# A change to a kernel

A Trainium2 kernel in raw Bass. Each change is traced through the code before it is run; then its result is given, and at the end why.

## The inputs

From the reference program:

~~~python
kernel_name = 'mk_metaformer_d4_conv_nhwc256_r4_afb31f'
~~~

The reference program's inputs, by name, type and shape:

~~~text
x: float32 [16, 16, 16, 64]
L0_conv_w1: float32 [64]
L0_conv_b1: float32 [1]
L0_conv_w2: float32 [64]
L0_conv_b2: float32 [1]
L0_conv_w3: float32 [64]
L0_conv_b3: float32 [1]
L0_ffn_attention_mask: float32 [8, 1, 1, 1024]
L0_ffn_wr: float32 [64, 1]
L0_ffn_br: float32 [1]
L0_ffn_w1: float32 [64, 256]
L0_ffn_b1: float32 [256]
L0_ffn_w2: float32 [256, 64]
L0_ffn_b2: float32 [64]
L1_conv_om_kernel: float32 [3, 3, 64, 27]
L1_conv_om_bias: float32 [27]
L1_conv_kernel: float32 [576, 64]
L1_conv_bias: float32 [64]
L1_ffn_gate_w: float32 [64, 8]
L1_ffn_gate_b: float32 [8]
L1_ffn_W1: float32 [8, 64, 128]
L1_ffn_b1: float32 [8, 128]
L1_ffn_W2: float32 [8, 128, 64]
L1_ffn_b2: float32 [8, 64]
L2_conv_W: float32 [64, 64]
L2_ffn_router_w: float32 [8, 64]
L2_ffn_w1: float32 [8, 64, 64]
L2_ffn_b1: float32 [8, 64]
L2_ffn_w2: float32 [8, 64, 64]
L2_ffn_b2: float32 [8, 64]
L3_conv_w: float32 [64, 64, 3, 3]
L3_conv_b: float32 [64]
L3_conv_u1: complex64 [64, 1, 1, 1]
L3_conv_u2: complex64 [1, 64, 1, 1]
L3_conv_u3: complex64 [1, 1, 3, 1]
L3_ffn_Wr: float32 [64, 8]
L3_ffn_br: float32 [8]
L3_ffn_ln_g: float32 [8, 64]
L3_ffn_ln_b: float32 [8, 64]
L3_ffn_W1: float32 [8, 64, 256]
L3_ffn_b1: float32 [8, 256]
L3_ffn_W2: float32 [8, 256, 64]
L3_ffn_b2: float32 [8, 64]
~~~

## The kernel

This version passes the check below. Parts that the changes do not touch are left out, as marked.

~~~python
from contextlib import ExitStack
import concourse.bass as bass
from concourse import mybir
F32 = mybir.dt.float32
F32R = mybir.dt.float32r
BF16 = mybir.dt.bfloat16
I32 = mybir.dt.int32
ALU = mybir.AluOpType
ACT = mybir.ActivationFunctionType
AX = mybir.AxisListType
P = 128
C = 64
IMG = 16
NT = 4
BLK = NT * P
PIX = IMG * IMG
E = 8
NB = 8
TAPS = 9
KEEP = PIX // 2 - 1
# ... lines 21 to 23 left out
EPS_C, EPS_T = 1e-6, 1e-5
EPS_OF = [EPS_C, EPS_T, EPS_C, EPS_T, EPS_C, EPS_T, EPS_C, EPS_T]
PADDED = (2, 6)
SPLIT0 = {0: 0, 1: 8, 2: 16, 3: 24, 5: 32, 6: 40, 7: 48}
# ... lines 28 to 34 stand in the diff
    ctx = ExitStack()
    with ctx:
        def sb(name, shape, dt=F32):
            return ctx.enter_context(nc.sbuf_tensor(name, shape, dt))
        def sem(name):
            return ctx.enter_context(nc.semaphore(name))
        banks = ctx.enter_context(nc.psum_tensor("banks", [P, 8, 512], F32))
        bank = [banks[:, i, :] for i in range(8)]
        X = sb("X", [P, NB * NT, C])
        V = [sb(f"V{u}", [P, NT, C]) for u in range(2)]
        XN = sb("XN", [P, NT, C])
        VT = [sb(f"VT{u}", [C, BLK]) for u in range(2)]
        VS = [sb(f"VS{u}", [P, BLK], F32R) for u in range(2)]
        region = sb("region", [P, 2 * NT * TAPS * C])
        scratch = sb("scratch", [P, 4096])
        def view(t, start, dims):
            size = 1
            for d in dims:
                size *= d
            ap = t[:, start:start + size]
            if len(dims) == 2:
                return ap.rearrange("p (a b) -> p a b", a=dims[0])
            return ap.rearrange("p (a b c) -> p a b c", a=dims[0], b=dims[1])
        VP = [sb(f"VP{u}", [P, 2, IMG + 2, IMG + 2], F32R) for u in range(2)]
        yt = sb("yt", [P, PIX])
# ... lines 60 to 65 left out
        ones = sb("ones", [P, PIX])
# ... lines 67 to 69 left out
        before = sb("before", [P, 2, PIX])
# ... lines 71 to 75 left out
        gcol = sb("gcol", [P, 4])
        rep_hi = sb("rep_hi", [P, 3, P], F32R)
        rep_lo = sb("rep_lo", [P, 3, P], F32R)
# ... lines 79 to 88 left out
        Ex = view(region, 0, (NT, PIX))
# ... lines 90 to 94 left out
        junk = sb("junk", [P, PIX])
# ... lines 96 to 98 left out
        wrow = sb("wrow", [P, BLK])
# ... lines 100 to 104 left out
        tmp = sb("tmp", [P, NT, C])
        OMK = view(scratch, 0, (TAPS, 3 * TAPS))
# ... lines 107 to 109 left out
        omt = sb("omt", [3 * TAPS, BLK])
        KC = view(scratch, 256, (TAPS, C))
# ... lines 112 to 120 left out
        HT = sb("HT", [HAT, 2, 2, BLK], BF16)
        XR = sb("XR", [P, 3, BLK])
        S = view(scratch, 0, (3, 2, BLK))
        Z = [view(region, u * NT * TAPS * C, (NT, TAPS * C)) for u in range(2)]
        Wg = {3: sb("Wg3", [P, E]), 5: sb("Wg5", [P, E]), 7: sb("Wg7", [C, E])}
        bg = {3: sb("bg3", [P, E]), 7: sb("bg7", [P, E])}
        W1 = {1: view(region, 0, (2, P)), 3: view(region, 256, (E, P)), 5: view(region, 1280, (E // 2, P)),
              7: view(region, 1792, (2 * E, P))}
# ... lines 129 to 136 left out
        hid = view(scratch, 0, (4, BLK))
# ... lines 138 to 145 left out
        cw = [sb(f"cw{u}", [P, NT, E]) for u in range(2)]
        cwT = sb("cwT", [E, BLK])
        prod = view(scratch, 4 * BLK, (NT, E, C))
# ... lines 149 to 158 stand in the diff
        Ki_lo = sb("Ki_lo", [P, TAPS, C], F32R)
        c6b = sb("c6b", [P, C])
        ct = sb("ct", [C, BLK])
# ... lines 162 to 176 left out
        bsq = sb("bsq", [C, 2])
# ... lines 178 to 198 left out
        vt_ready = sem("vt_ready")
# ... lines 200 to 210 left out
        block_done = sem("block_done")
        a_rows = sem("a_rows")
# ... lines 213 to 220 left out
        y_ready = sem("y_ready")
# ... lines 222 to 242 left out
        xr_psum = sem("xr_psum")
        xr_ready = sem("xr_ready")
        yr_psum = sem("yr_psum")
# ... lines 246 to 251 stand in the diff
        ch_req = sem("ch_req")
        ch_pe = sem("ch_pe")
        ch_act = sem("ch_act")
# ... lines 255 to 262 left out
        def bcast(ap, n):
            return row(ap).to_broadcast([n, ap.shape[0]])
        loads = [
# ... lines 266 to 276 left out
            (We[:], a["L2_conv_W"]),
# ... lines 278 to 290 left out
        for rows in (slice(0, C), slice(C, P)):
            loads += [
                (gcol[rows, 0:1], col(a["L0_conv_w1"])), (gcol[rows, 1:2], col(a["L0_conv_w2"])),
                (gcol[rows, 2:3], col(a["L0_conv_w3"])), (gcol[rows, 3:4], a["L0_ffn_wr"]),
# ... lines 295 to 303 left out
        def trips(eng, s, body):
            with eng.Fori(0, NB // 2 - 1) as i:
                body(i, s, s, 0)
            body(NB // 2 - 1, s, s + 1, NB)
# ... lines 308 to 318 left out
        def _(sp):
            for b in range(NB):
                sp.dma_start(X[:, NT * b:NT * b + NT, :], x_v[:, NT * b:NT * b + NT, :]).then_inc(x_loaded, 16)
# ... lines 322 to 324 left out
            with sp.Fori(0, NB) as b:
                sp.wait_ge(block_done, b + (7 * NB + 1 + CREDIT))
                sp.dma_start(out_v[:, bass.ds(b * NT, NT), :], X[:, bass.ds(b * NT, NT), :]).then_inc(stored, 16)
            sp.wait_ge(stored, 16 * NB)
        @block.gpsimd
        def _(pool):
            steps = [0]
            def link(ins):
                steps[0] += 1
                ins.then_inc(pool_step, 1)
                pool.wait_ge(pool_step, steps[0])
# ... lines 336 to 397 left out
            def seg1(n):
                d_step()
                products(dc[:, 0], 0)
                add(cs[:, 0], cp[:, 1, 0], cp[:, 0, 1])
                sub(cs[:, 1], cp[:, 0, 0], cp[:, 1, 1])
                sum3(dc[:, 1], cs[:].rearrange("p r (h w) -> p r h w", h=3))
                for r2 in range(2):
                    d2 = dc[:, 0].rearrange("p r (h w) -> p r h w", h=1).to_broadcast([P, 2, 3, 3])
                    ins = pool.tensor_tensor(cp4[:, r2], d2, over(dc[:, 1, r2], 2, 1), ALU.mult)
                link(ins)
                sub(qv[:, 0], cp[:, 0, 0], cp[:, 1, 1])
                add(qv[:, 1], cp[:, 0, 1], cp[:, 1, 0])
                pool.wait_ge(ch_act, n * 3 + 3)
                times_q(T1[:])
                add(cs[0:C, 0], cp[0:C, 0, 0], cp[0:C, 1, 1])
                sub(cs[0:C, 1], cp[0:C, 1, 0], cp[0:C, 0, 1])
                sum9(vb)
                mul(bsq[:], vb[:], vb[:])
                pool.nop().then_inc(ch_req, 1)
# ... lines 417 to 430 left out
            def seg2(n):
                pool.wait_ge(ch_act, n * 3 + 4)
# ... lines 433 to 441 left out
            def inverse(j, norm, scale):
                if scale is None:
                    link(pool.tensor_scalar(factor(11), norm, 1e-12, None, ALU.add))
                else:
                    link(pool.tensor_scalar(factor(11), norm, scale, 1e-12, ALU.mult, ALU.add))
                link(pool.tensor_tensor(factor(j), factor(11), minus1[:], ALU.pow))
            def seg3(n):
                pool.wait_ge(ch_act, n * 3 + 5)
# ... lines 450 to 462 left out
                pool.tensor_scalar(Mm[:].rearrange("p r k -> p (r k)"), msum[:, 0:2 * TAPS], factor(10), None, ALU.mult)
                pool.tensor_scalar(vc[:, 0], dc[:, 1, 0], factor(3), None, ALU.mult)
                pool.tensor_scalar(vc[:, 1], dc[:, 1, 1], factor(3), -1.0, ALU.mult, ALU.mult)
                link(pool.tensor_scalar(va[:], au[:], scl[0:C, 9:10], None, ALU.mult))
# ... lines 467 to 472 left out
            link(pool.tensor_scalar(vb[:, 1:2], vb[:, 1:2], -1.0, None, ALU.mult))
            link(pool.tensor_copy(vc[:], ubc[:].rearrange("p h r -> p r h")))
            pool.nop().then_inc(ch_req, 1)
            pool.wait_ge(ch_act, 2)
            link(pool.tensor_copy(Mm[:].rearrange("p r k -> p (r k)"), msum[:, 0:2 * TAPS]))
            rewind()
            def sigma():
# ... lines 480 to 484 left out
                pool.tensor_tensor(invsig[:], factor(0), factor(1), ALU.mult).then_inc(sig_ready, 1)
            def prep(b, s):
                if s == 8:
                    return
                pool.wait_ge(var_ready, b + (NB * s + 1))
                pool.tensor_tensor(rstd[:], vareps[:], neghalf[:], ALU.pow).then_inc(rstd_ready, 1)
                if s == 7:
                    pool.wait_ge(var2_ready, b + 1)
                    pool.tensor_tensor(rstd[:], vareps[:], neghalf[:], ALU.pow).then_inc(rstd2_ready, 1)
            def powers(m):
                pool.wait_ge(lg_ready, m + 1)
                pool.tensor_tensor(ex[:].rearrange("p t e -> p (t e)"), euler[:],
# ... lines 497 to 507 stand in the diff
                    elif not wrap:
# ... lines 509 to 517 stand in the diff
                prep(1, s)
# ... lines 519 to 525 stand in the diff
            def copy_turned(dst, ready):
                for h in range(2):
                    ins = act.activation(dst.rearrange("c (m h n) -> c m h n", m=2, h=2)[:, :, h, :],
                                         bank[6][h * C:(h + 1) * C, 0:2 * P].rearrange("c (m n) -> c m n", m=2), ACT.Copy)
                ins.then_inc(ready, 1)
            def pad(b, s, u):
                act.wait_ge(vt_ready, b + (NB * s + 1))
                act.activation(VP[u][:, :, 1:IMG + 1, 1:IMG + 1],
                               VS[u][:].rearrange("c (m y x) -> c m y x", m=2, y=IMG), ACT.Copy).then_inc(vp_ready, 1)
            def prep(b, s, u, padded=True):
                act.wait_ge(v_turned, b + (NB * s + 1 + CREDIT))
                if s in (4, 7):
                    copy_turned(VT[u][:], vt_ready)
                if s == 7:
                    act.wait_ge(xn_turned, b + 1)
                if s in SPLIT0:
                    copy_turned(VS[u][0:C], hi_ready)
                if s in PADDED and padded:
                    pad(b, s, u)
            def slot1(n):
                act.wait_ge(ch_pe, n * 3 + 3)
                act.activation(T1[:], bank[6][0:C, 256:256 + 2 * TAPS].rearrange("p (k r) -> p r k", r=2),
                               ACT.Copy).then_inc(ch_act, 1)
            def slot2(n):
                act.wait_ge(ch_pe, n * 3 + 4)
                v = bank[6][0:C, 256:256 + 2 * TAPS].rearrange("p (k r) -> p r k", r=2)
                act.activation(U[:, 0, :], v[:, 1, :], ACT.Copy, scale=-1.0)
                act.activation(U[:, 1:3, :], v, ACT.Copy).then_inc(ch_act, 1)
            def slot3(n):
                act.wait_ge(ch_pe, n * 3 + 5)
                act.activation(msum[:], bank[6][:, 280:280 + 2 * TAPS + 4], ACT.Copy).then_inc(ch_act, 1)
            def prep_ahead(i, u, s, s_next, wrap):
                if u == 0 and s_next < 8:
                    prep(i * 2 + 2 - wrap, s_next, 0)
                elif u == 1 and not wrap:
                    prep(i * 2 + 3, s, 1)
            def gate_stage(i, s, s_next, wrap):
                for u in range(2):
                    b = i * 2 + u
                    act.wait_ge(a_bias, b + 1)
                    for t in range(NT):
                        ins = act.activation(Ex[:, t, :], bank[2 * u][:, (t // 2) * PIX:(t // 2 + 1) * PIX], ACT.Exp,
# ... lines 568 to 579 stand in the diff
                act.wait_ge(h_psum, n + 1)
                act.wait_ge(l2_done, n + 1)
                slot = (u * per + c) % 4
                act.activation(hid[:, slot, :], bank[c % 2][:, :], func, bias=bias).then_inc(h_ready, 1)
            def topk_stage(i, s, s_next, wrap):
                for u in range(2):
                    for c in range(2):
                        hidden(i, u, s, c, ACT.Gelu_apprx_tanh, b1b[:, c:c + 1])
                    (slot1 if u == 0 else slot3)(i + STEP0[s])
                    if u == 0:
                        slot2(i + STEP0[s])
                    prep_ahead(i, u, s, s_next, wrap)
# ... lines 592 to 594 left out
            def hats_start(b):
# ... lines 596 to 598 left out
                act.activation(emask[:], om[:, :, 2 * TAPS:3 * TAPS], ACT.Exp, scale=-1.0).then_inc(emask_ready, 1)
            def hats_form(b, v):
# ... lines 601 to 604 left out
                act.activation(flat, flat, ACT.Relu, bias=1.0, scale=-1.0).then_inc(hat_made, 1)
# ... lines 606 to 613 left out
            def ht_out(g, slot, taps):
                act.wait_ge(ht_psum, g + 1)
                act.activation(HT[:, slot, 0:taps, :].rearrange("r k n -> r (k n)"),
                               bank[7][0:HAT, 0:taps * BLK // 2].bitcast(BF16), ACT.Copy).then_inc(ht_ready, 1)
# ... lines 618 to 621 left out
            def deform_start(s):
# ... lines 623 to 627 left out
                prep(1, s, 1)
# ... lines 629 to 637 left out
            def deform_stage(i, s, s_next, wrap):
                for u in range(2):
                    b = i * 2 + u
                    v = 1 - u
                    more = u == 0 or not wrap
# ... lines 643 to 648 left out
                    slot1(b + STEP0[s])
                    ht_out(g + 2, (5 * u + 2) % 2, 2)
                    xr_out(n + 3, 3)
                    if more:
# ... lines 653 to 657 left out
                    if more:
                        hats_part(hb, v, 0)
                        z_out(z + 1, v, 1)
                    if u == 0:
                        prep(i * 2 + 2 - wrap, s_next, 0, padded=False)
                    elif not wrap:
                        prep(i * 2 + 3, s, 1, padded=False)
                    xr_out(n + 6, 6)
                    if more:
# ... lines 667 to 669 left out
                    if more:
                        z_out(z + 2, v, 2)
                    slot2(b + STEP0[s])
# ... lines 673 to 675 left out
                    if more:
                        ht_out(g + 5, (5 * u + 5) % 2, 2)
                        z_out(z + 3, v, 3)
                    slot3(b + STEP0[s])
                    if more:
# ... lines 681 to 683 left out
                        offsets_out(b + 2)
                        hats_start(b + 2)
            def expert_stage(i, s, s_next, wrap):
# ... lines 687 to 707 stand in the diff
                    prep_ahead(i, u, s, s_next, wrap)
            act.preload_act_table(ACT.Exp)
            slot2(-1)
            act.wait_ge(ch_pe, 2)
            act.activation(msum[:, 0:2 * TAPS], bank[6][:, 280:280 + 2 * TAPS], ACT.Copy).then_inc(ch_act, 1)
            prep(0, 0, 0)
            prep(1, 0, 1)
            trips(act, 0, gate_stage)
            act.preload_act_table(ACT.Gelu_apprx_tanh)
            prep(1, 1, 1)
            trips(act, 1, topk_stage)
            act.preload_act_table(ACT.Exp)
            deform_start(2)
            trips(act, 2, deform_stage)
# ... lines 722 to 727 stand in the diff
            pe.sem_inc(v_turned, CREDIT)
            pe.sem_inc(l2_done, 4)
            pe.sem_inc(s_used, 3)
# ... lines 731 to 747 left out
            def contract(vec):
                m = bank[6][:, 280:280 + 2 * TAPS]
                pe.matmul(m, vec[:, 0:1].to_broadcast([C, P]), U[:, 0:2, :].rearrange("p r k -> p (r k)"),
                          start=True, stop=False)
                pe.matmul(m, vec[:, 1:2].to_broadcast([C, P]), U[:, 1:3, :].rearrange("p r k -> p (r k)"),
                          start=False, stop=True).then_inc(ch_pe, 1)
            def slot1(n):
                pe.wait_ge(ch_req, n * 3 + 1)
                pe.matmul(bank[6][:, 276:277], ones[0:C, 0:P], ones[0:C, 0:1], start=True, stop=True)
                times(lambda k: Ko[:, :, k], va)
            def slot2(n):
                pe.wait_ge(ch_act, n * 3 + 3)
                pe.wait_ge(ch_req, n * 3 + 2)
                pe.matmul(bank[6][:, 298:300], ones[0:C, 0:P], bsq[:], start=True, stop=True)
                times(lambda k: Ki[:, k, :], vb)
            def slot3(n):
                pe.wait_ge(ch_act, n * 3 + 4)
                pe.wait_ge(ch_req, n * 3 + 3)
                pe.matmul(bank[6][:, 300:302], ones[0:C, 0:P], asq[:], start=True, stop=True)
                contract(au)
# ... lines 768 to 770 left out
            pe.wait_ge(ch_act, 1)
            contract(va)
            pe.wait_ge(ch_act, 2)
            def turn_v(b, s, u):
                if s or not isinstance(b, int) or b:
                    pe.wait_ge(vt_ready, b + NB * s)
                if s == 7 and (not isinstance(b, int) or b):
                    pe.wait_ge(xt_ready, b)
                pe.wait_ge(v_ready, b + (NB * s + 1))
                for m in range(2):
                    ins = pe.transpose(bank[6][:, m * P:(m + 1) * P], V[u][:, 2 * m:2 * m + 2, :].rearrange("p t c -> p (t c)"),
                                       ident[:])
                ins.then_inc(v_turned, 1)
            def turn_xn(b, s, u):
                if s == 7:
                    pe.wait_ge(xn_ready, b + 1)
                    pe.wait_ge(vt_ready, b + (NB * s + 1))
# ... lines 788 to 791 left out
            def prep(b, s, u):
                turn_v(b, s, u)
                turn_xn(b, s, u)
            def prep_ahead(part, i, u, s, s_next, wrap):
                if u == 0 and s_next < 8:
                    part(i * 2 + 2 - wrap, s_next, 0)
                elif u == 1 and not wrap:
                    part(i * 2 + 3, s, 1)
            def exact(out, hi, lo, u):
                pe.matmul(out, hi, VS[u][:], start=True, stop=False)
# ... lines 802 to 825 stand in the diff
                    pe.wait_ge(vt_ready, b + (NB * s + 1))
                    pe.wait_ge(block_done, b + (NB * s + 1))
                    exact(bank[2 + u][:, :], rep_hi[:, 2, :], rep_lo[:, 2, :], u).then_inc(b_row, 1)
                    for c in range(2):
                        pe.wait_ge(h_ready, i * 4 + (2 * u + c + 1))
                        exact(bank[c][:, :], W1_hi[1][:, c, :], W1_lo[1][:, c, :], u).then_inc(h_psum, 1)
                    pe.wait_ge(vt_ready, b + (NB * s + 2))
                    (slot1 if u == 0 else slot3)(i + STEP0[s])
                    pe.wait_ge(h_ready, i * 4 + (2 * u + 2 + CREDIT))
# ... lines 835 to 840 left out
                    if u == 0:
                        slot2(i + STEP0[s])
                    pe.wait_ge(ch_act, i * 3 + (3 * STEP0[s] + 4 + u))
                    prep_ahead(prep, i, u, s, s_next, wrap)
# ... lines 845 to 913 left out
            def deform_stage(i, s, s_next, wrap):
                for u in range(2):
                    b = i * 2 + u
                    v = 1 - u
                    more = u == 0 or not wrap
# ... lines 919 to 921 left out
                    step = b + STEP0[s]
# ... lines 923 to 949 left out
                    pe.wait_ge(block_done, b + (NB * s + CREDIT))
# ... lines 951 to 969 left out
                    pe.wait_ge(ch_act, step * 3 + 3)
                    if u == 0:
                        prep(i * 2 + 2 - wrap, s_next, 0)
                    elif not wrap:
                        prep(i * 2 + 3, s, 1)
# ... lines 975 to 979 left out
                    if more:
                        z_next(2, 5)
                    pe.wait_ge(vt_ready, b + (NB * s + 3) if more else NB * s + NB + 1)
                    slot2(step)
# ... lines 984 to 987 left out
                    if more:
# ... lines 989 to 993 left out
                    slot3(step)
                    if more:
# ... lines 996 to 1010 left out
                    turn_output(bank[1][:, PIX:2 * PIX])
                    if not wrap:
                        turn_offsets()
            def logits(m, s, u):
                for t in range(NT):
                    v = VT[u][:, t * P:(t + 1) * P] if s == 7 else tokens(u, t)
                    ins = pe.matmul(bank[7][:, E * t:E * (t + 1)], v, Wg[s][:], start=True, stop=True)
                ins.then_inc(logits_ready, 1)
            def expert_start(s):
                logits(MOE0[s], s, 0)
                prep(1, s, 1)
            def expert_stage(i, s, s_next, wrap):
                per = MOE[s]
                for u in range(2):
                    b = i * 2 + u
                    m = b + MOE0[s]
                    more = u == 0 or not wrap
                    if more:
                        pe.wait_ge(vt_ready, b + (NB * s + 2))
# ... lines 1030 to 1035 stand in the diff
                        n = i * (2 * per) + (CHUNK0[s] + u * per + c)
                        pe.wait_ge(h_ready, n + 1)
                        exact(bank[c % 2][:, :], W1_hi[s][:, c, :], W1_lo[s][:, c, :], u).then_inc(h_psum, 1)
                    def second(c):
                        n = i * (2 * per) + (CHUNK0[s] + u * per + c)
                        pe.wait_ge(h_ready, n + 1 + CREDIT)
# ... lines 1042 to 1052 left out
                    for c in range(per):
                        if c + 1 < per:
                            first(c + 1)
                        if c == 0:
# ... lines 1057 to 1062 stand in the diff
                        second(c)
                        if c == BIAS_AT[s]:
                            pe.wait_ge(cwt_ready, m + 1)
                            pe.wait_ge(lg_ready, m + (2 if more else 1))
                            for t in range(NT):
# ... lines 1068 to 1100 stand in the diff
                    pe.wait_ge(vp_ready, b + (NB + 1))
                    pe.wait_ge(block_done, b + (NB * s + 1))
                    for k in range(TAPS):
# ... lines 1104 to 1106 left out
                    ins.then_inc(y_ready, 1)
                    prep_ahead(prep, i, u, s, s_next, wrap)
                    pe.wait_ge(yt_ready, b + (NB + 1))
                    pe.matmul(bank[2 + u][:, PIX:PIX + 1], ones[0:C, 0:P], ones[0:C, 0:1], start=True, stop=True)
# ... lines 1111 to 1113 left out
            prep(0, 0, 0)
            for s, stage in enumerate((gate_stage, topk_stage, deform_stage, expert_stage, attention_stage,
                                       expert_stage, conv_stage, expert_stage)):
                if s:
                    pe.wait_ge(block_done, NB * s + CREDIT)
                if s == 2:
# ... lines 1120 to 1125 stand in the diff
        @block.vector
        def _(vec):
            steps = [0]
# ... lines 1129 to 1133 left out
            def link(ins):
                mark(ins)
                settle()
# ... lines 1137 to 1141 left out
            vec.sem_inc(block_done, CREDIT)
            vec.sem_inc(h_ready, CREDIT)
# ... lines 1144 to 1148 left out
            for j, k in enumerate((0, 2, 3)):
                w = gcol[:, k:k + 1].to_broadcast([P, P])
                link(vec.tensor_copy(rep_hi[:, j, :], w))
                mark(vec.tensor_tensor(rep_lo[:, j, :], w, rep_hi[:, j, :].bitcast(F32), ALU.subtract))
# ... lines 1153 to 1200 left out
            def prep_norm(b, s, u):
                vec.wait_ge(rstd_ready, b + (NB * s + 1))
                vec.wait_ge(v_turned, b + (NB * s + 1))
# ... lines 1204 to 1207 left out
                if s == 7:
                    vec.wait_ge(v_ready, b + (NB * s + 1))
# ... lines 1210 to 1217 left out
            def prep_split(b, s, u):
                if s in SPLIT0:
# ... lines 1220 to 1224 left out
                    ins.then_inc(xt_ready if s == 7 else vt_ready, 1)
# ... lines 1226 to 1236 left out
            def xblock(b):
                return X[:, bass.ds(b * NT, NT), :]
            def gate_stage(i, s, s_next, wrap):
                for u in range(2):
                    b = i * 2 + u
                    rows = bank[2 * u][:, :].rearrange("p (m n) -> p m n", m=2)
                    vec.wait_ge(a_rows, b + 1)
# ... lines 1244 to 1265 left out
                    vec.tensor_tensor(feats[:], num[:], den[:], ALU.mult).then_inc(a_feat, 1)
# ... lines 1267 to 1272 left out
                    ins.then_inc(block_done, 1)
                    vec.wait_ge(block_done, b + (1 + CREDIT))
# ... lines 1275 to 1277 left out
            def topk_stage(i, s, s_next, wrap):
                for u in range(2):
# ... lines 1280 to 1305 left out
                    vec.tensor_tensor(xblock(b), XV[:], tmp[:], ALU.add).then_inc(block_done, 1)
                    ahead(prep_split, i, u, s, s_next, wrap)
                    rewind()
                    vec.wait_ge(block_done, b + (NB * s + 1 + CREDIT))
# ... lines 1310 to 1340 left out
            def products(n, k, p):
# ... lines 1342 to 1345 left out
                vec.tensor_tensor(S[:, k % 3], pair(p), xr, ALU.mult).then_inc(s_ready, 1)
# ... lines 1347 to 1356 left out
            def deform_stage(i, s, s_next, wrap):
                for u in range(2):
                    b = i * 2 + u
                    v = 1 - u
                    more = u == 0 or not wrap
# ... lines 1362 to 1389 left out
                    vec.tensor_scalar(yt[:], bank[1][:, 0:PIX], kcb[:], None, ALU.add).then_inc(yt_ready, 1)
                    vec.wait_ge(y_turned, b + 1)
                    vec.tensor_tensor(xblock(b), xblock(b), bank[1][:, PIX:2 * PIX].rearrange("p (t c) -> p t c", t=NT),
                                      ALU.add).then_inc(block_done, 1)
                    rewind()
                    vec.wait_ge(block_done, b + (NB * s + 1 + CREDIT))
            def wide(ap):
                return ap.rearrange("p (t o) -> p t o", o=1).to_broadcast([P, NT, E])
            def choose(m, s):
# ... lines 1399 to 1407 left out
                link(vec.scalar_tensor_tensor(sc[:], lg[:], 0.0, prio[:], ALU.is_equal, ALU.mult))
                link(vec.tensor_reduce(mx[:], sc[:], AX.X, ALU.max))
                link(vec.tensor_tensor(oh1[:], sc[:], wide(mx[:]), ALU.is_equal))
                link(vec.scalar_tensor_tensor(l2[:], oh1[:], -1e30, lg[:], ALU.mult, ALU.add))
                link(vec.tensor_reduce(mx[:], l2[:], AX.X, ALU.max))
                link(vec.tensor_tensor(oh2[:], l2[:], wide(mx[:]), ALU.is_equal))
                link(vec.tensor_tensor(sc[:], oh2[:], prio[:], ALU.mult))
                link(vec.tensor_reduce(mx[:], sc[:], AX.X, ALU.max))
                link(vec.tensor_tensor(oh2[:], sc[:], wide(mx[:]), ALU.is_equal))
                link(vec.tensor_tensor(oh1[:], oh1[:], oh2[:], ALU.add))
            def weigh(m, s, u):
                vec.wait_ge(ex_ready, m + 1)
                link(vec.tensor_reduce(zz[:], ex[:], AX.X, ALU.add))
                mark(vec.tensor_tensor(oh1[:], oh1[:], ex[:], ALU.mult))
                link(vec.reciprocal(zz[:], zz[:]))
                link(vec.tensor_tensor(cw[u][:], oh1[:], wide(zz[:]), ALU.mult))
                if s != 3:
                    link(vec.tensor_reduce(zz[:], cw[u][:], AX.X, ALU.add))
                    link(vec.tensor_scalar(zz[:], zz[:], 1e-12, None, ALU.max))
                    link(vec.reciprocal(zz[:], zz[:]))
                    link(vec.tensor_tensor(cw[u][:], cw[u][:], wide(zz[:]), ALU.mult))
# ... lines 1429 to 1436 left out
            def expert_stage(i, s, s_next, wrap):
                per = MOE[s]
                for u in range(2):
                    b = i * 2 + u
                    m = b + MOE0[s]
                    more = u == 0 or not wrap
                    ahead(prep_stats, i, u, s, s_next, wrap)
                    if more:
                        choose(m + 1, s)
                    if s == 5:
                        link(vec.tensor_tensor(XV[:], xblock(b), V[u][:], ALU.add))
                    ahead(prep_norm, i, u, s, s_next, wrap)
                    vec.wait_ge(b2_ready, m + 1)
                    link(vec.tensor_tensor(XV[:], XV[:] if s == 5 else xblock(b),
                                           bank[7][:, 256:512].rearrange("p (t c) -> p t c", t=NT), ALU.add))
                    vec.nop().then_inc(b2_used, 1)
                    if more:
# ... lines 1454 to 1456 left out
                    for t in range(NT):
                        mark(vec.tensor_tensor(prod[:, t], bank[2 + t][:, :].rearrange("p (e c) -> p e c", e=E),
                                               cw[u][:, t, :].rearrange("p (e o) -> p e o", o=1).to_broadcast([P, E, C]), ALU.mult))
                        settle()
                        vec.sem_inc(y_used, 1)
                    for t in range(NT):
                        mark(vec.tensor_reduce(summed[:, t, :], prod[:, t].rearrange("p e c -> p c e"), AX.X, ALU.add))
                    settle()
# ... lines 1465 to 1487 stand in the diff
                for u in range(2):
                    b = i * 2 + u
                    ahead(prep_stats, i, u, s, s_next, wrap)
                    link(vec.tensor_tensor(tmp[:], xblock(b), c6b[:].rearrange("p (o c) -> p o c", o=1).to_broadcast([P, NT, C]),
# ... lines 1492 to 1494 left out
                    vec.wait_ge(y_ready, b + (NB + 1))
                    vec.tensor_copy(ct[:], bank[4 + u][0:C, :]).then_inc(yt_ready, 1)
                    vec.wait_ge(sig_ready, 1)
                    vec.wait_ge(y_turned, b + (NB + 1))
                    vec.scalar_tensor_tensor(xblock(b), bank[2 + u][:, 0:PIX].rearrange("p (t c) -> p t c", t=NT),
                                             invsig[:, 0:1], tmp[:], ALU.mult, ALU.add).then_inc(block_done, 1)
                    rewind()
                    vec.wait_ge(block_done, b + (NB * s + 1 + CREDIT))
# ... lines 1503 to 1506 left out
            for s, stage in enumerate((gate_stage, topk_stage, deform_stage, expert_stage, attention_stage,
# ... lines 1508 to 1510 left out
                elif s in MOE:
                    expert_start(s)
                else:
# ... lines 1514 to 1519 stand in the diff
_UNUSED = ("L0_ffn_attention_mask",)
def kernel(**inputs):
    import numpy as _np
# ... lines 1523 to 1527 left out
    for name, value in inputs.items():
# ... lines 1529 to 1531 left out
        if name in _SPLIT:
            name = _SPLIT[name]
            v = v.reshape(-1).view(_np.float32).reshape(-1, 2)
# ... lines 1535 to 1540 left out
~~~

## The check

Each version is built for the chip and then run in the instruction-level simulator with its race detector on. The run must end, and the outputs must be finite and agree with the reference within bounds. A version can fail by a data race, a semaphore race, a deadlock, NaN or inf, wrong values, a read of memory that it has not written, or a refusal by the build. The simulator fills memory that was never written with NaN and refuses most reads of bytes that still belong to an earlier tile. The race detector takes semaphore waits and drains, with what follows from them, as order. Queue order serves between TensorE's matmuls and transposes, except in the row-tile case below; on another engine it does not order a compute instruction's write after an earlier compute instruction's read, whatever the distance. It also counts as data races, when nothing orders them, two engines on one PSUM bank and 32-partition quadrant, reads included; two matmuls from different row tiles of one tiling mode into one bank and quadrant; and two Pool instructions in which different Q7 cores both read or both write the same 16 partitions, the cores being counted from each operand's start partition. A wait on an engine's compute instruction covers its earlier compute instructions. Most reads of SBUF or PSUM bytes last written under another tensor's name are refused, padding included.

## Change 1, to the kernel above

~~~diff
--- before.py
+++ after.py
@@ -28,7 +28,7 @@
 MOE = {3: 8, 5: 4, 7: 16}
 CHUNK0 = {1: 0, 3: 16, 5: 80, 7: 112}
 MOE0 = {3: 0, 5: 8, 7: 16}
-STEP0 = {0: 0, 1: 8, 2: 12}
+STEP0 = {0: 0, 1: 4, 2: 8, 3: 16}
 BIAS_AT = {3: 3, 5: 1, 7: 7}
 CREDIT = 2
 def metaformer(nc, a, out):
@@ -149,10 +149,10 @@
         summed = sb("summed", [P, NT, C])
         We = sb("We", [C, C])
         ssq = sb("ssq", [P, NT])
-        inv2 = sb("inv2", [P, NT])
-        relu = view(region, 0, (2, BLK))
-        sim = view(region, 2 * BLK, (2, BLK))
-        tval = sb("tval", [P, NT, C])
+        inv2 = [sb(f"inv2{u}", [P, NT]) for u in range(2)]
+        relu = [view(region, 2 * BLK * u, (2, BLK)) for u in range(2)]
+        sim = [view(region, 2 * BLK * (2 + u), (2, BLK)) for u in range(2)]
+        tval = [sb(f"tval{u}", [P, NT, C]) for u in range(2)]
         Ko = sb("Ko", [C, C, TAPS])
         Ki = sb("Ki", [C, TAPS, C])
         Ki_hi = sb("Ki_hi", [P, TAPS, C], F32R)
@@ -246,6 +246,7 @@
         s_ready = sem("s_ready")
         s_used = sem("s_used")
         e_psum = sem("e_psum")
+        t_psum = sem("t_psum")
         relu_ready = sem("relu_ready")
         sim_ready = sem("sim_ready")
         tval_ready = sem("tval_ready")
@@ -497,11 +498,10 @@
                                    lg[:].rearrange("p t e -> p (t e)"), ALU.pow).then_inc(ex_ready, 1)
             def body(i, s, s_next, wrap):
                 for u in range(2):
-                    every = s in STEP0 and s != 1
-                    step = None if s not in STEP0 else i * 2 + (STEP0[s] + u) if every else i + STEP0[s]
-                    if step is not None and (every or u == 0):
+                    step = None if s not in STEP0 else i * 2 + (STEP0[s] + u) if s == 2 else i + STEP0[s]
+                    if s in (0, 1) and u == 0 or s == 2:
                         seg1(step)
-                    if step is not None and not every and u == 1:
+                    if s in (0, 1) and u == 1:
                         seg3(step)
                     if u == 0:
                         prep(i * 2 + 2 - wrap, s_next)
@@ -509,9 +509,11 @@
                         prep(i * 2 + 3, s)
                     if s in MOE and (u == 0 or not wrap):
                         powers(i * 2 + (MOE0[s] + u + 1))
-                    if step is not None and (every or u == 0):
+                    if s == 3 and u == 0:
+                        seg1(step)
+                    if s in (0, 1) and u == 0 or s == 2 or s == 3 and u == 1:
                         seg2(step)
-                    if every:
+                    if s == 2 or s == 3 and u == 1:
                         seg3(step)
             prep(0, 0)
             for s in range(8):
@@ -519,7 +521,7 @@
                 if s in MOE:
                     powers(MOE0[s])
                 trips(pool, s, body)
-                if s == 2:
+                if s == 3:
                     sigma()
         @block.scalar
         def _(act):
@@ -568,12 +570,12 @@
                                              bias=ebias[:, t:t + 1], scale=x1[:, t:t + 1],
                                              accum_out=den[:, t:t + 1])
                     ins.then_inc(a_exp, 1)
-                    slot1(b + STEP0[s])
+                    (slot1 if u == 0 else slot3)(i + STEP0[s])
                     act.wait_ge(a_feat, b + 1)
                     act.activation(egate[:], feats[:], ACT.Exp, scale=-1.0).then_inc(a_gate, 1)
-                    slot2(b + STEP0[s])
+                    if u == 0:
+                        slot2(i + STEP0[s])
                     prep_ahead(i, u, s, s_next, wrap)
-                    slot3(b + STEP0[s])
             def hidden(i, u, s, c, func, bias):
                 per = 2 if s == 1 else MOE[s]
                 n = i * (2 * per) + (CHUNK0[s] + u * per + c)
@@ -687,21 +689,29 @@
                 per = MOE[s]
                 for u in range(2):
                     m = i * 2 + (MOE0[s] + u)
+                    if s in STEP0 and u == 0:
+                        slot1(i + STEP0[s])
                     for c in range(per):
                         hidden(i, u, s, c, ACT.Gelu, b1[s][:, c:c + 1])
+                        if s in STEP0 and u == 1 and c == BIAS_AT[s] + 1:
+                            slot2(i + STEP0[s])
                         if c == 1:
                             act.wait_ge(cw_turned, m + 1)
                             act.activation(cwT[:], bank[6][0:E, :], ACT.Copy).then_inc(cwt_ready, 1)
                     prep_ahead(i, u, s, s_next, wrap)
+                    if s in STEP0 and u == 1:
+                        slot3(i + STEP0[s])
+            def similarities(m, u):
+                for j in range(2):
+                    act.wait_ge(e_psum, m + (j + 1))
+                    act.activation(relu[u][:, j, :], bank[2 * u + j][:, :], ACT.Relu).then_inc(relu_ready, 1)
+                act.wait_ge(relu_ready, m + 2)
+                act.activation(sim[u].rearrange("p m n -> p (m n)"), relu[u].rearrange("p m n -> p (m n)"),
+                               ACT.Square).then_inc(sim_ready, 1)
             def attention_stage(i, s, s_next, wrap):
                 for u in range(2):
-                    b = i * 2 + u
-                    for m in range(2):
-                        act.wait_ge(e_psum, i * 4 + (2 * u + m + 1))
-                        act.activation(relu[:, m, :], bank[m][:, :], ACT.Relu).then_inc(relu_ready, 1)
-                    act.wait_ge(relu_ready, i * 4 + (2 * u + 2))
-                    act.activation(sim[:].rearrange("p m n -> p (m n)"), relu[:].rearrange("p m n -> p (m n)"),
-                                   ACT.Square).then_inc(sim_ready, 1)
+                    if u == 0 or not wrap:
+                        similarities(i * 4 + 2 * (u + 1), 1 - u)
                     prep_ahead(i, u, s, s_next, wrap)
             def conv_stage(i, s, s_next, wrap):
                 for u in range(2):
@@ -722,6 +732,8 @@
             act.preload_act_table(ACT.Gelu)
             for s, stage in enumerate((expert_stage, attention_stage, expert_stage, conv_stage, expert_stage), 3):
                 prep(1, s, 1)
+                if s == 4:
+                    similarities(0, 0)
                 trips(act, s, stage)
         @block.tensor
         def _(pe):
@@ -802,24 +814,28 @@
                 return pe.matmul(out, lo, VS[u][:], start=False, stop=True)
             def tokens(u, t):
                 return VS[u][:, t * P:(t + 1) * P].bitcast(F32)
+            def gate_rows(b, u):
+                for j in range(2):
+                    exact(bank[2 * u + j][:, :], rep_hi[:, j, :], rep_lo[:, j, :], u)
+                for t in range(NT):
+                    ins = pe.matmul(bank[4 + u][:, t:t + 1], tokens(u, t), gcol[:, 1:2], start=True, stop=True)
+                ins.then_inc(a_rows, 1)
+            def gate_start(s):
+                pe.wait_ge(vt_ready, 1)
+                gate_rows(0, 0)
+                prep(1, s, 1)
             def gate_stage(i, s, s_next, wrap):
                 for u in range(2):
                     b = i * 2 + u
-                    pe.wait_ge(vt_ready, b + 1)
-                    pe.wait_ge(block_done, b + 1)
-                    for j in range(2):
-                        exact(bank[2 * u + j][:, :], rep_hi[:, j, :], rep_lo[:, j, :], u)
-                    for t in range(NT):
-                        ins = pe.matmul(bank[4 + u][:, t:t + 1], tokens(u, t), gcol[:, 1:2], start=True, stop=True)
-                    ins.then_inc(a_rows, 1)
                     pe.wait_ge(vt_ready, b + 2)
-                    slot1(b + STEP0[s])
-                    slot2(b + STEP0[s])
-                    pe.wait_ge(ch_act, i * 6 + (3 * (STEP0[s] + u) + 4))
+                    (slot1 if u == 0 else slot3)(i + STEP0[s])
+                    if u == 0 or not wrap:
+                        pe.wait_ge(block_done, b + 2)
+                        gate_rows(b + 1, 1 - u)
+                    if u == 0:
+                        slot2(i + STEP0[s])
+                    pe.wait_ge(ch_act, i * 3 + (3 * STEP0[s] + 4 + u))
                     prep_ahead(prep, i, u, s, s_next, wrap)
-                    if u == 0 or not wrap:
-                        pe.wait_ge(vt_ready, b + 3)
-                    slot3(b + STEP0[s])
             def topk_stage(i, s, s_next, wrap):
                 for u in range(2):
                     b = i * 2 + u
@@ -1030,6 +1046,8 @@
                         pe.wait_ge(lg_ready, m + 1)
                         pe.wait_ge(b2_used, m + 1)
                         logits(m + 1, s, 1 - u)
+                    if s in STEP0 and u == 0:
+                        slot1(i + STEP0[s])
                     if s == 7:
                         pe.wait_ge(xt_ready, b + 1)
                     def first(c):
@@ -1057,6 +1075,8 @@
                             pe.wait_ge(cw_ready, m + 1)
                             pe.wait_ge(xt_ready if s == 7 else vt_ready, b + (2 if s == 7 else NB * s + 2) if more
                                        else NB * (1 if s == 7 else s + 1) + (0 if s == 7 else 1))
+                            if s in STEP0 and u == 0:
+                                pe.wait_ge(ch_act, i * 3 + (3 * STEP0[s] + 3))
                             for t in range(NT):
                                 ins = pe.transpose(bank[6][0:E, t * P:(t + 1) * P], cw[u][:, t, :], ident[:])
                             ins.then_inc(cw_turned, 1)
@@ -1068,33 +1088,48 @@
                                 ins = pe.matmul(bank[7][:, 256 + t * C:256 + (t + 1) * C], cwT[:, t * P:(t + 1) * P], b2[s][:],
                                                 start=True, stop=True)
                             ins.then_inc(b2_ready, 1)
+                            if s in STEP0 and u == 1:
+                                slot2(i + STEP0[s])
+                                pe.wait_ge(ch_act, i * 3 + (3 * STEP0[s] + 4))
                         if c == per - 2:
                             prep_ahead(turn_v, i, u, s, s_next, wrap)
                     prep_ahead(turn_xn, i, u, s, s_next, wrap)
+                    if s in STEP0 and u == 1:
+                        pe.wait_ge(vt_ready, NB * (s + 1) + 1 if wrap else b + (NB * s + 3))
+                        slot3(i + STEP0[s])
+            def attention_products(u):
+                for t in range(NT):
+                    ins = pe.matmul(bank[7][:, 256 + t * C:256 + (t + 1) * C], VT[u][:, t * P:(t + 1) * P], We[:],
+                                    start=True, stop=True)
+                ins.then_inc(t_psum, 1)
+                for t in range(NT):
+                    m = t // 2
+                    ins = pe.matmul(bank[2 * u + m][:, (t % 2) * PIX:(t % 2 + 1) * PIX], VT[u][:, t * P:(t + 1) * P],
+                                    VT[u][:, m * PIX:(m + 1) * PIX], start=True, stop=True)
+                    if t % 2:
+                        ins.then_inc(e_psum, 1)
+            def attention_start(s):
+                attention_products(0)
+                prep(1, s, 1)
             def attention_stage(i, s, s_next, wrap):
                 for u in range(2):
                     b = i * 2 + u
-                    pe.wait_ge(vt_ready, b + (NB * s + 1))
-                    pe.wait_ge(block_done, b + (NB * s + CREDIT))
-                    for t in range(NT):
-                        pe.matmul(bank[7][:, 256 + t * C:256 + (t + 1) * C], VT[u][:, t * P:(t + 1) * P], We[:],
-                                  start=True, stop=True)
-                    for t in range(NT):
-                        m = t // 2
-                        ins = pe.matmul(bank[m][:, (t % 2) * PIX:(t % 2 + 1) * PIX], VT[u][:, t * P:(t + 1) * P],
-                                        VT[u][:, m * PIX:(m + 1) * PIX], start=True, stop=True)
-                        if t % 2:
-                            ins.then_inc(e_psum, 1)
-                    prep_ahead(prep, i, u, s, s_next, wrap)
+                    if u == 0 or not wrap:
+                        pe.wait_ge(vt_ready, b + (NB * s + 2))
+                        pe.wait_ge(tval_ready, b + 1)
+                        pe.wait_ge(relu_ready, i * 4 + (2 * u + 2))
+                        attention_products(1 - u)
+                    pe.wait_ge(block_done, b + (NB * s + 1))
                     pe.wait_ge(sim_ready, b + 1)
                     pe.wait_ge(tval_ready, b + 1)
                     for t in range(NT):
                         m = t // 2
                         for j in range(2):
                             o = j * PIX + (t % 2) * P
-                            ins = pe.matmul(bank[4 + u][:, t * C:(t + 1) * C], sim[:, m, o:o + P], tval[:, 2 * m + j, :],
+                            ins = pe.matmul(bank[4 + u][:, t * C:(t + 1) * C], sim[u][:, m, o:o + P], tval[u][:, 2 * m + j, :],
                                             start=(j == 0), stop=(j == 1))
                     ins.then_inc(y_ready, 1)
+                    prep_ahead(prep, i, u, s, s_next, wrap)
             def conv_stage(i, s, s_next, wrap):
                 for u in range(2):
                     b = i * 2 + u
@@ -1120,6 +1155,10 @@
                     deform_start(s)
                 elif s in MOE:
                     expert_start(s)
+                elif s == 0:
+                    gate_start(s)
+                elif s == 4:
+                    attention_start(s)
                 else:
                     prep(1, s, 1)
                 trips(pe, s, stage)
@@ -1465,23 +1504,27 @@
                     vec.tensor_tensor(xblock(b), XV[:], summed[:], ALU.add).then_inc(block_done, 1)
                     rewind()
                     vec.wait_ge(block_done, b + (NB * s + 1 + CREDIT))
+            def attention_values(b, u):
+                link(vec.tensor_tensor(tmp[:], V[u][:], V[u][:], ALU.mult))
+                link(vec.tensor_reduce(ssq[:], tmp[:], AX.X, ALU.add))
+                link(vec.tensor_scalar(ssq[:], ssq[:], 1e-12, None, ALU.max))
+                link(vec.reciprocal(inv2[u][:], ssq[:]))
+                vec.wait_ge(t_psum, b + 1)
+                vec.tensor_tensor(tval[u][:], bank[7][:, 256:512].rearrange("p (t c) -> p t c", t=NT), scale_of(u),
+                                  ALU.mult).then_inc(tval_ready, 1)
+            def scale_of(u):
+                return inv2[u][:].rearrange("p (t o) -> p t o", o=1).to_broadcast([P, NT, C])
             def attention_stage(i, s, s_next, wrap):
                 for u in range(2):
                     b = i * 2 + u
-                    link(vec.tensor_tensor(tmp[:], V[u][:], V[u][:], ALU.mult))
-                    link(vec.tensor_reduce(ssq[:], tmp[:], AX.X, ALU.add))
-                    link(vec.tensor_scalar(ssq[:], ssq[:], 1e-12, None, ALU.max))
-                    link(vec.reciprocal(inv2[:], ssq[:]))
-                    scale = inv2[:].rearrange("p (t o) -> p t o", o=1).to_broadcast([P, NT, C])
-                    vec.wait_ge(e_psum, i * 4 + (2 * u + 2))
-                    vec.tensor_tensor(tval[:], bank[7][:, 256:512].rearrange("p (t c) -> p t c", t=NT), scale,
-                                      ALU.mult).then_inc(tval_ready, 1)
                     ahead(prep_stats, i, u, s, s_next, wrap)
+                    if u == 0 or not wrap:
+                        attention_values(b + 1, 1 - u)
                     ahead(prep_norm, i, u, s, s_next, wrap)
+                    vec.wait_ge(y_ready, b + 1)
+                    link(vec.tensor_tensor(tmp[:], bank[4 + u][:, 0:256].rearrange("p (t c) -> p t c", t=NT), scale_of(u), ALU.mult))
+                    vec.tensor_tensor(xblock(b), xblock(b), tmp[:], ALU.add).then_inc(block_done, 1)
                     ahead(prep_split, i, u, s, s_next, wrap)
-                    vec.wait_ge(y_ready, b + 1)
-                    link(vec.tensor_tensor(tmp[:], bank[4 + u][:, 0:256].rearrange("p (t c) -> p t c", t=NT), scale, ALU.mult))
-                    vec.tensor_tensor(xblock(b), xblock(b), tmp[:], ALU.add).then_inc(block_done, 1)
                     rewind()
                     vec.wait_ge(block_done, b + (NB * s + 1 + CREDIT))
             def conv_stage(i, s, s_next, wrap):
@@ -1514,6 +1557,8 @@
                     prep_stats(1, s)
                     prep_norm(1, s, 1)
                     prep_split(1, s, 1)
+                    if s == 4:
+                        attention_values(0, 0)
                     rewind()
                 trips(vec, s, stage)
 _SPLIT = {"L3_conv_u1": "u1", "L3_conv_u2": "u2", "L3_conv_u3": "u3"}
~~~

### Trace

1. Hunks in order.
   - STEP0 becomes {0:0, 1:4, 2:8, 3:16}.
   - inv2, relu, sim and tval are doubled (region views, plus about 1 KiB per partition). Semaphore t_psum is new.
   - Pool body: stage 0 runs one chain step per trip, and stage 3 gains seg1/seg2/seg3. `sigma()` moves to s == 3.
   - ACT: gate slots are re-spaced, expert stage 3 gains slots, and `similarities` runs a block ahead.
   - PE: gate_rows runs a block ahead, slots enter expert_stage on bank 6, and attention products run ahead on banks 2u, 2u+1 and 7.
   - DVE: attention_values runs a block ahead, and prep_split moves after block_done.

2. Step numbers. Stage 0 uses n = 0..3, stage 1 uses 4..7, stage 2 uses 8..15 and stage 3 uses 16..19. That is 20 steps, as the old 8 + 4 + 8 gave. Each step adds 3 to ch_req, ch_pe and ch_act. Entering stage 3, ch_req = 1 + 16·3 = 49, which meets slot1(16), `ch_req, n * 3 + 1`.

3. Gate stage, PE. gate_start waits vt_ready 1 and fills banks 0, 1 and 4. That DVE increment comes after the rep_hi setup.
   - Trip 0, u=0: vt_ready 2, slot1(0), block_done 2 (met by CREDIT), then gate_rows(1,1) on banks 2, 3 and 5.
   - u=1: vt_ready 3, slot3(0), block_done 3 (block 0 finished), then gate_rows(2,0) on banks 0, 1 and 4.
   - Last trip, b=7: vt_ready 9 is stage 1 block 0, turned by u=0's prep(0,1,0). No rows follow.
   
   VS[u] is rewritten only after the v_turned of a later PE transpose. Matmuls complete in program order by the Trainium skill's TensorE page, so gate_rows has read it by then.

4. Does gate's bank 6 collide? slot2 at u=0 and slot3 at u=1 are followed by `ch_act, i*3 + (…+4+u)`: 4 at u=0 and 5 at u=1, so ACT has copied out before turn_v writes. slot3 copies columns 280..301 and needs 298:300 from slot2. Between them turn_v writes only 0:256, so those words survive.

5. Gate deadlock? At u=0 Pool runs seg1, prep and seg2. seg1 needs ACT slot1, which needs PE slot1, which needs the preceding ch_req. ACT slot1 sits behind a_bias, fed by rows already issued. At u=1 slot3 needs seg2, which needs slot2. No edge points back.

6. Expert stage 3, u=0. PE waits vt_ready b+26 (block b+1 evacuated), then slot1(16+i) writes bank 6. The cw transposes cover columns 0:512 of bank 6, so T1 must be copied out first: `pe.wait_ge(ch_act, i * 3 + (3 * STEP0[s] + 3))` = 51 at i=0, exactly slot1's ACT increment. ACT runs slot1 before its hidden chunks, so the wait is reachable.

7. Expert stage 3, u=1. The cw transposes come at c=0, before slot2, so they cannot destroy 298:300. At c=3 PE has issued first(4) and second(3), waited cwt_ready, then runs slot2 and waits ch_act 52 (i=0). ACT does slot2 after hidden c == BIAS_AT+1 = 4, whose matmul is issued. hidden(4) needs l2_done for chunk 0, also issued. No cycle. turn_v at c=6 touches 0:256 only.

8. slot3 at the end of u=1 waits vt_ready b+27 (block b+2) or, on wrap, 33 (stage 4 block 0). Both transposes were issued earlier, at u=1's c=6 and u=0's c=6. The position of DVE's prep_split in this stage is left out.
   
   No PE wait follows slot3, so could the next bank 6 write meet ACT's msum read? In the loop the next such write is slot1, waiting ch_req n·3+4, which Pool raises after seg3's `ch_act, n * 3 + 5`. After n=19 the next write is turn_v(1,4,1): it waits v_ready 34. prep_norm waits rstd_ready 34, and Pool's prep(1,4) runs after seg3(19) has seen ch_act 62. That chain orders it; v_ready's own increment line is left out.

9. Pool order in stage 3. seg1 sits after powers in u=0, seg2/seg3 after powers in u=1. DVE's prep_stats and choose run at the head of each half, so var_ready and lg_ready arrive. sigma then reads factors after step 19; its reader waits sig_ready in stage 6.

10. Attention counts. Products add 1 to t_psum and 2 to e_psum per block. similarities(0,0) waits e_psum 1 and 2, then relu_ready 2. Trip 0, u=0 has m=2 into relu[1], u=1 has m=4 into relu[0]. At i=3, u=0, m=14 is block 7, and u=1 on wrap is skipped. Banks match: block b+1 uses 2(1−u)+j on both engines.

11. attention_start has no vt_ready wait of its own for VT[0]. Stage 3's last u=1 waited vt_ready 33 on this queue, and block_done 34 frees banks 0..5 and 7.

12. Reuse in attention.
   - products(b+1) wait tval_ready b+1 (bank 7 read) and relu_ready 2b+2.
   - relu[u] for b+2: e_psum comes from products(b+2), issued after y(b), which waited sim_ready b+1. So the Square's read is finished, and sim[u]'s PE read too.
   - tval[u] and inv2[u] are rewritten for b+2 after DVE saw y_ready b+1 and linked the scaled read.
   - bank 4+u is guarded by `block_done, b + (NB * s + 1)`, finishing block b−1.
   - VT[u] is overwritten after turn_v(b+2), behind y(b).

13. DVE same-queue reads. attention_values(b+1) reads V[1-u] written an iteration earlier, covered by the closing block_done wait; V[1] in the first trip is covered by the links inside attention_values(0,0). Could prep_norm clobber tmp? tmp is written after it here, and y_ready no longer implies v_ready(b+2). prep_norm's body is partly left out, so nothing printed shows a conflict.

14. Cycle in attention? DVE needs t_psum b+2, which PE gives before y(b). PE's y(b) needs sim and tval of b, both earlier. On wrap u=0, prep_split waits on ACT's copy, after similarities(7), whose products are already issued. Stage 5's logits read VS[0]: block_done 42 follows that prep_split on DVE.

15. Views: sim[1] ends at 4096 of region's 4608. Z covered that memory in stage 2, long finished. Growth is about 1 KiB; the total cannot be formed.

16. Weighing: no fault is found. The riskiest new access is bank 6 shared by chain slots and cw transposes in stage 3, closed by `pe.wait_ge(ch_act, i * 3 + (3 * STEP0[s] + 3))` and the ch_act +4 wait. The remaining risk lies in omitted lines. The forecast is a pass.

Verdict before the run: it passes the check (chance of passing: 80 in 100).

### Result

The version passed the check.

## Why change 1 passed

A near version produced NaN or inf:

~~~text
NonfiniteError: bsq has 10 nonfinite elements, 7.8125%
~~~

From that version to this one:

~~~diff
--- before.py
+++ after.py
@@ -690,8 +690,10 @@
                 for u in range(2):
                     m = i * 2 + (MOE0[s] + u)
-                    if s in STEP0:
-                        (slot1 if u == 0 else slot2)(i + STEP0[s])
+                    if s in STEP0 and u == 0:
+                        slot1(i + STEP0[s])
                     for c in range(per):
                         hidden(i, u, s, c, ACT.Gelu, b1[s][:, c:c + 1])
+                        if s in STEP0 and u == 1 and c == BIAS_AT[s] + 1:
+                            slot2(i + STEP0[s])
                         if c == 1:
                             act.wait_ge(cw_turned, m + 1)
@@ -1045,8 +1047,6 @@
                         pe.wait_ge(b2_used, m + 1)
                         logits(m + 1, s, 1 - u)
-                    if s in STEP0:
-                        if not more:
-                            pe.wait_ge(vt_ready, NB * (s + 1) + 1)
-                        (slot1 if u == 0 else slot2)(i + STEP0[s])
+                    if s in STEP0 and u == 0:
+                        slot1(i + STEP0[s])
                     if s == 7:
                         pe.wait_ge(xt_ready, b + 1)
@@ -1076,6 +1076,6 @@
                             pe.wait_ge(xt_ready if s == 7 else vt_ready, b + (2 if s == 7 else NB * s + 2) if more
                                        else NB * (1 if s == 7 else s + 1) + (0 if s == 7 else 1))
-                            if s in STEP0:
-                                pe.wait_ge(ch_act, i * 3 + (3 * STEP0[s] + 3 + u))
+                            if s in STEP0 and u == 0:
+                                pe.wait_ge(ch_act, i * 3 + (3 * STEP0[s] + 3))
                             for t in range(NT):
                                 ins = pe.transpose(bank[6][0:E, t * P:(t + 1) * P], cw[u][:, t, :], ident[:])
@@ -1089,4 +1089,7 @@
                                                 start=True, stop=True)
                             ins.then_inc(b2_ready, 1)
+                            if s in STEP0 and u == 1:
+                                slot2(i + STEP0[s])
+                                pe.wait_ge(ch_act, i * 3 + (3 * STEP0[s] + 4))
                         if c == per - 2:
                             prep_ahead(turn_v, i, u, s, s_next, wrap)
~~~

The place most likely to break is PSUM bank 6 in stage 3. `slot2` puts the sums of `bsq[:]` in `bank[6][:, 298:300]`, and ACT reads them only in `slot3`, through `bank[6][:, 280:280 + 2 * TAPS + 4]`, columns 280 to 301. The `cw` transposes write `bank[6][0:E, t * P:(t + 1) * P]`: columns 0 to 511 on partitions 0 to 7.

Here the u=1 transposes are issued at c=0, and `slot2` at `c == BIAS_AT[s]`, which is 3. Before it, `pe.wait_ge(cwt_ready, m + 1)` shows that ACT has read the transposed weights out. Between `slot2` and `slot3` the printed bank 6 writes are those of `turn_v`, columns 0 to 255.

The near version issued `slot2` at the head of u=1, so the transposes overwrote columns 298 and 299 on eight partitions. Its wait, `3 + u`, saw `U` copied out but did not save the norm. Likely, Pool then inverted expert weights, many of them zero, as norms, and the iteration blew up. Ten of the 128 elements of `bsq` fits at most 16 on eight partitions; the message names neither partitions nor writer.

The deciding rule comes from the code: a later transpose into a PSUM bank replaces the columns it covers, on the partitions it writes, even where they are still to be read.

On a chip. No chip run of this version is shown, and a pass in the simulator leaves that open.

The trace in hindsight. Step 7 decided it: the transposes "come at c=0, before slot2", and `cwt_ready` is waited first.

Step 12 is false in "finishing block b−1": `block_done` reaching b + 33 includes CREDIT 2 and 32 earlier increments, so b − 1 blocks of stage 4 are done, the last being b − 2. That is the previous user of bank 4+u, so the guard still suffices.

Step 16 is false in "closed by" the two `ch_act` waits: the near version waited for the same values, 51 and 52 at i=0, and failed. The waits see `T1` and `U` copied out, but only the position of `slot2`, after the transposes, keeps columns 298 and 299.

Steps 8 and 13 rested partly on left-out lines, and step 15 could not form the space total; the pass settles these for the build and simulator.

To carry over. When a chain of matmuls is interleaved with other users of its PSUM bank, follow each result to its last reader, which may be a later slot. A wait that covers one copied-out result does not protect another left in the bank.
